# Message stage: period of the edge groups whose last two tiles are gathered on TensorE, and the lead of the key conversion

A Trainium2 kernel in raw Bass, reviewed for correctness before it was run.

## The reference

~~~python
import numpy as np
import jax
import jax.numpy as jnp
def _softmax(x, axis=-1):
    return jax.nn.softmax(x, axis=axis)
def _gelu(x):
    return jax.nn.gelu(x, approximate=True)
def _silu(x):
    return jax.nn.silu(x)
def _sigmoid(x):
    return jax.nn.sigmoid(x)
def _layernorm(x, axis=-1, eps=1e-05):
    m = jnp.mean(x, axis=axis, keepdims=True)
    v = jnp.var(x, axis=axis, keepdims=True)
    return (x - m) / jnp.sqrt(v + eps)
def _scatter_add(tgt, idx, src, axis=0):
    return tgt.at[idx].add(src)
def _segment_sum(src, seg, n):
    return jax.ops.segment_sum(src, seg, n)
kernel_name = 'mk_gnn_preln_d4_gnn_r32_286106'
def setup_inputs(seed: int=0):
    np.random.seed(seed)
    _w = jnp.asarray
    def _rec_inputs():
        import jax
        import jax.numpy as jnp
        _gk = jax.random.key(seed)
        x = -0.000202 + 1 * jax.random.normal(jax.random.fold_in(_gk, 1), (3125, 64), jnp.float32)
        _s = jax.random.randint(jax.random.fold_in(_gk, 2), (50000,), 0, 3125, jnp.int32)
        _d = jax.random.randint(jax.random.fold_in(_gk, 3), (50000,), 0, 3125, jnp.int32)
        _loop = jnp.arange(3125, dtype=jnp.int32)
        src = jnp.concatenate([_s, _d, _loop])
        dst = jnp.concatenate([_d, _s, _loop])
        _o = jnp.argsort(dst, stable=True)
        src = src[_o]
        dst = dst[_o]
        edge_attr_32 = 0.000283511 + 1.00007 * jax.random.normal(jax.random.fold_in(_gk, 12), (103125, 32), jnp.float32)
        edge_attr_64 = -2.25437e-05 + 0.999858 * jax.random.normal(jax.random.fold_in(_gk, 13), (103125, 64), jnp.float32)
        edge_weight = jax.random.uniform(jax.random.fold_in(_gk, 15), (103125,), jnp.float32, 0.0, 0.999999)
        return (x, src, dst, edge_attr_32, edge_attr_64, edge_weight)
    x, src, dst, edge_attr_32, edge_attr_64, edge_weight = _rec_inputs()
    def _L0_gnn_setup():
        import jax, jax.numpy as jnp
        import numpy as np
        N_NODES = 3125
        N_EDGES = 50000
        D = 64
        K = 10
        ALPHA = 0.1
        key = jax.random.key(seed)
        kx, kw, kb, ks, kd = jax.random.split(key, 5)
        x = jax.random.normal(kx, (N_NODES, D), dtype=jnp.float32)
        lim = 1.0 / np.sqrt(D)
        W = jax.random.uniform(kw, (D, D), minval=-lim, maxval=lim, dtype=jnp.float32)
        b = jax.random.uniform(kb, (D,), minval=-lim, maxval=lim, dtype=jnp.float32)
        src = jax.random.randint(ks, (N_EDGES,), 0, N_NODES, dtype=jnp.int32)
        dst = jax.random.randint(kd, (N_EDGES,), 0, N_NODES, dtype=jnp.int32)
        return {'x': x, 'W': W, 'b': b, 'src': src, 'dst': dst}
    _L0_gnn_all = _L0_gnn_setup()
    _L0_gnn_in = {k: v for k, v in _L0_gnn_all.items() if k in ('W', 'b')}
    del _L0_gnn_all
    def _L1_gnn_setup():
        import jax, jax.numpy as jnp
        import numpy as np
        N_NODES = 3125
        N_EDGES = 50000
        D = 64
        def _gcn_norm(edge_index, edge_weight, n):
            src = jnp.concatenate([edge_index[0], jnp.arange(n, dtype=edge_index.dtype)])
            dst = jnp.concatenate([edge_index[1], jnp.arange(n, dtype=edge_index.dtype)])
            w = jnp.concatenate([edge_weight, jnp.ones((n,), edge_weight.dtype)])
            deg = jax.ops.segment_sum(w, dst, num_segments=n)
            dinv = jnp.where(deg > 0, jax.lax.rsqrt(deg), 0.0)
            norm = dinv[src] * w * dinv[dst]
            return (src, dst, norm)
        def _gcn_conv(x, W, b, src, dst, norm, n):
            h = x @ W
            msg = h[src] * norm[:, None]
            out = jax.ops.segment_sum(msg, dst, num_segments=n)
            return out + b
        key = jax.random.key(seed)
        ks = jax.random.split(key, 9)
        x = jax.random.normal(ks[0], (N_NODES, D), dtype=jnp.float32)
        edge_index = jax.random.randint(ks[1], (2, N_EDGES), 0, N_NODES, dtype=jnp.int64)
        edge_attr = jax.random.uniform(ks[2], (N_EDGES,), dtype=jnp.float32)
        def glorot(k, din, dout):
            s = np.sqrt(6.0 / (din + dout)).astype(np.float32)
            return jax.random.uniform(k, (din, dout), jnp.float32, -s, s)
        return {'x': x, 'edge_index': edge_index, 'edge_attr': edge_attr, 'W1': glorot(ks[3], D, D), 'b1': jnp.zeros((D,), jnp.float32), 'W2': glorot(ks[4], D, D), 'b2': jnp.zeros((D,), jnp.float32), 'W3': glorot(ks[5], D, D), 'b3': jnp.zeros((D,), jnp.float32)}
    _L1_gnn_all = _L1_gnn_setup()
    _L1_gnn_in = {k: v for k, v in _L1_gnn_all.items() if k in ('W1', 'b1', 'W2', 'b2', 'W3', 'b3')}
    del _L1_gnn_all
    def _L2_gnn_setup():
        import math
        import jax, jax.numpy as jnp
        import numpy as np
        N_NODES = 50000
        N_EDGES = 18750
        IN_CH = 64
        HEADS = 2
        C = 64
        HC = HEADS * C
        EDGE_DIM = 32
        def _layernorm(x, g, b, eps=1e-05):
            m = jnp.mean(x, axis=-1, keepdims=True)
            v = jnp.mean(jnp.square(x - m), axis=-1, keepdims=True)
            return (x - m) / jnp.sqrt(v + eps) * g + b
        key = jax.random.key(seed)
        ks = jax.random.split(key, 12)
        s = 0.05
        return {'x': jax.random.normal(ks[0], (N_NODES, IN_CH), jnp.float32), 'edge_index': jax.random.randint(ks[1], (2, N_EDGES), 0, N_NODES, dtype=jnp.int64), 'edge_attr': jax.random.normal(ks[2], (N_EDGES, EDGE_DIM), jnp.float32), 'Wq': s * jax.random.normal(ks[3], (IN_CH, HC), jnp.float32), 'bq': jnp.zeros((HC,), jnp.float32), 'Wk': s * jax.random.normal(ks[4], (IN_CH, HC), jnp.float32), 'bk': jnp.zeros((HC,), jnp.float32), 'Wv': s * jax.random.normal(ks[5], (IN_CH, HC), jnp.float32), 'bv': jnp.zeros((HC,), jnp.float32), 'We': s * jax.random.normal(ks[6], (EDGE_DIM, HC), jnp.float32), 'Wp': s * jax.random.normal(ks[7], (HC, IN_CH), jnp.float32), 'bp': jnp.zeros((IN_CH,), jnp.float32), 'ln1_g': jnp.ones((IN_CH,), jnp.float32), 'ln1_b': jnp.zeros((IN_CH,), jnp.float32), 'ln2_g': jnp.ones((IN_CH,), jnp.float32), 'ln2_b': jnp.zeros((IN_CH,), jnp.float32), 'W1': s * jax.random.normal(ks[8], (IN_CH, IN_CH), jnp.float32), 'b1': jnp.zeros((IN_CH,), jnp.float32), 'W2': s * jax.random.normal(ks[9], (IN_CH, IN_CH), jnp.float32), 'b2': jnp.zeros((IN_CH,), jnp.float32)}
    _L2_gnn_all = _L2_gnn_setup()
    _L2_gnn_in = {k: v for k, v in _L2_gnn_all.items() if k in ('Wq', 'bq', 'Wk', 'bk', 'Wv', 'bv', 'We', 'Wp', 'bp', 'ln1_g', 'ln1_b', 'ln2_g', 'ln2_b', 'W1', 'b1', 'W2', 'b2')}
    del _L2_gnn_all
    def _L3_gnn_setup():
        import jax, jax.numpy as jnp
        import numpy as np
        N_NODES = 3125
        N_EDGES = 31250
        D_H = 64
        D_E = 64
        D_M = 64
        D_O = 64
        key = jax.random.key(seed)
        ks = jax.random.split(key, 8)
        hid = jax.random.normal(ks[0], (N_NODES, D_H), dtype=jnp.float32)
        edge_feat = jax.random.normal(ks[1], (N_EDGES, D_E), dtype=jnp.float32)
        src = jax.random.randint(ks[2], (N_EDGES,), 0, N_NODES)
        dst = jax.random.randint(ks[3], (N_EDGES,), 0, N_NODES)
        W1 = jax.random.normal(ks[4], (D_E + D_H, D_M), dtype=jnp.float32) * (1.0 / np.sqrt(D_E + D_H))
        b1 = jnp.zeros((D_M,), dtype=jnp.float32)
        W2 = jax.random.normal(ks[5], (D_M + D_H, D_O), dtype=jnp.float32) * (1.0 / np.sqrt(D_M + D_H))
        b2 = jnp.zeros((D_O,), dtype=jnp.float32)
        return {'hid': hid, 'edge_feat': edge_feat, 'src': src, 'dst': dst, 'W1': W1, 'b1': b1, 'W2': W2, 'b2': b2}
    _L3_gnn_all = _L3_gnn_setup()
    _L3_gnn_in = {k: v for k, v in _L3_gnn_all.items() if k in ('W1', 'b1', 'W2', 'b2')}
    del _L3_gnn_all
    return {'x': x, 'src': src, 'dst': dst, 'edge_attr_32': edge_attr_32, 'edge_attr_64': edge_attr_64, 'edge_weight': edge_weight, 'L0_gnn_W': _L0_gnn_in['W'], 'L0_gnn_b': _L0_gnn_in['b'], 'L1_gnn_W1': _L1_gnn_in['W1'], 'L1_gnn_b1': _L1_gnn_in['b1'], 'L1_gnn_W2': _L1_gnn_in['W2'], 'L1_gnn_b2': _L1_gnn_in['b2'], 'L1_gnn_W3': _L1_gnn_in['W3'], 'L1_gnn_b3': _L1_gnn_in['b3'], 'L2_gnn_Wq': _L2_gnn_in['Wq'], 'L2_gnn_bq': _L2_gnn_in['bq'], 'L2_gnn_Wk': _L2_gnn_in['Wk'], 'L2_gnn_bk': _L2_gnn_in['bk'], 'L2_gnn_Wv': _L2_gnn_in['Wv'], 'L2_gnn_bv': _L2_gnn_in['bv'], 'L2_gnn_We': _L2_gnn_in['We'], 'L2_gnn_Wp': _L2_gnn_in['Wp'], 'L2_gnn_bp': _L2_gnn_in['bp'], 'L2_gnn_ln1_g': _L2_gnn_in['ln1_g'], 'L2_gnn_ln1_b': _L2_gnn_in['ln1_b'], 'L2_gnn_ln2_g': _L2_gnn_in['ln2_g'], 'L2_gnn_ln2_b': _L2_gnn_in['ln2_b'], 'L2_gnn_W1': _L2_gnn_in['W1'], 'L2_gnn_b1': _L2_gnn_in['b1'], 'L2_gnn_W2': _L2_gnn_in['W2'], 'L2_gnn_b2': _L2_gnn_in['b2'], 'L3_gnn_W1': _L3_gnn_in['W1'], 'L3_gnn_b1': _L3_gnn_in['b1'], 'L3_gnn_W2': _L3_gnn_in['W2'], 'L3_gnn_b2': _L3_gnn_in['b2']}
def reference(x, src, dst, edge_attr_32, edge_attr_64, edge_weight, L0_gnn_W, L0_gnn_b, L1_gnn_W1, L1_gnn_b1, L1_gnn_W2, L1_gnn_b2, L1_gnn_W3, L1_gnn_b3, L2_gnn_Wq, L2_gnn_bq, L2_gnn_Wk, L2_gnn_bk, L2_gnn_Wv, L2_gnn_bv, L2_gnn_We, L2_gnn_Wp, L2_gnn_bp, L2_gnn_ln1_g, L2_gnn_ln1_b, L2_gnn_ln2_g, L2_gnn_ln2_b, L2_gnn_W1, L2_gnn_b1, L2_gnn_W2, L2_gnn_b2, L3_gnn_W1, L3_gnn_b1, L3_gnn_W2, L3_gnn_b2):
    import jax
    import jax.numpy as jnp
    def _L0_gnn_ref(x, W, b, src, dst):
        import jax, jax.numpy as jnp
        import numpy as np
        N_NODES = 3125
        N_EDGES = 50000
        D = 64
        K = 10
        ALPHA = 0.1
        h0 = x @ W + b
        ones = jnp.ones((src.shape[0],), dtype=x.dtype)
        deg_out = jax.ops.segment_sum(ones, src, num_segments=N_NODES)
        deg_in = jax.ops.segment_sum(ones, dst, num_segments=N_NODES)
        norm_src = jnp.where(deg_out > 0, jax.lax.rsqrt(jnp.maximum(deg_out, 1.0)), 0.0)[:, None]
        norm_dst = jnp.where(deg_in > 0, jax.lax.rsqrt(jnp.maximum(deg_in, 1.0)), 0.0)[:, None]
        h = h0
        for _ in range(K):
            msg = (h * norm_src)[src]
            agg = jax.ops.segment_sum(msg, dst, num_segments=N_NODES)
            h = (1.0 - ALPHA) * (agg * norm_dst) + ALPHA * h0
        return h
    def _L1_gnn_ref(x, edge_index, edge_attr, W1, b1, W2, b2, W3, b3):
        import jax, jax.numpy as jnp
        import numpy as np
        N_NODES = 3125
        N_EDGES = 50000
        D = 64
        def _gcn_norm(edge_index, edge_weight, n):
            src = jnp.concatenate([edge_index[0], jnp.arange(n, dtype=edge_index.dtype)])
            dst = jnp.concatenate([edge_index[1], jnp.arange(n, dtype=edge_index.dtype)])
            w = jnp.concatenate([edge_weight, jnp.ones((n,), edge_weight.dtype)])
            deg = jax.ops.segment_sum(w, dst, num_segments=n)
            dinv = jnp.where(deg > 0, jax.lax.rsqrt(deg), 0.0)
            norm = dinv[src] * w * dinv[dst]
            return (src, dst, norm)
        def _gcn_conv(x, W, b, src, dst, norm, n):
            h = x @ W
            msg = h[src] * norm[:, None]
            out = jax.ops.segment_sum(msg, dst, num_segments=n)
            return out + b
        n = x.shape[0]
        src, dst, norm = _gcn_norm(edge_index, edge_attr, n)
        h = jax.nn.relu(_gcn_conv(x, W1, b1, src, dst, norm, n))
        h = jax.nn.relu(_gcn_conv(h, W2, b2, src, dst, norm, n))
        return _gcn_conv(h, W3, b3, src, dst, norm, n)
    def _L2_gnn_ref(x, edge_index, edge_attr, Wq, bq, Wk, bk, Wv, bv, We, Wp, bp, ln1_g, ln1_b, ln2_g, ln2_b, W1, b1, W2, b2):
        import math
        import jax, jax.numpy as jnp
        import numpy as np
        N_NODES = 50000
        N_EDGES = 18750
        IN_CH = 64
        HEADS = 2
        C = 64
        HC = HEADS * C
        EDGE_DIM = 32
        def _layernorm(x, g, b, eps=1e-05):
            m = jnp.mean(x, axis=-1, keepdims=True)
            v = jnp.mean(jnp.square(x - m), axis=-1, keepdims=True)
            return (x - m) / jnp.sqrt(v + eps) * g + b
        n = x.shape[0]
        residual = x
        h = _layernorm(x, ln1_g, ln1_b)
        q = (h @ Wq + bq).reshape(n, HEADS, C)
        k = (h @ Wk + bk).reshape(n, HEADS, C)
        v = (h @ Wv + bv).reshape(n, HEADS, C)
        src, tgt = (edge_index[0], edge_index[1])
        e = (edge_attr @ We).reshape(-1, HEADS, C)
        qi = q[tgt]
        kj = k[src] + e
        vj = v[src] + e
        alpha = jnp.sum(qi * kj, axis=-1) / math.sqrt(C)
        amax = jax.ops.segment_max(alpha, tgt, num_segments=n)
        ex = jnp.exp(alpha - amax[tgt])
        den = jax.ops.segment_sum(ex, tgt, num_segments=n)
        a = ex / (den[tgt] + 1e-08)
        agg = jax.ops.segment_sum(a[:, :, None] * vj, tgt, num_segments=n)
        out = agg.reshape(n, HC) @ Wp + bp
        out = out + residual
        res2 = out
        o = _layernorm(out, ln2_g, ln2_b)
        o = jax.nn.gelu(o @ W1 + b1, approximate=False) @ W2 + b2
        return o + res2
    def _L3_gnn_ref(hid, edge_feat, src, dst, W1, b1, W2, b2):
        import jax, jax.numpy as jnp
        import numpy as np
        N_NODES = 3125
        N_EDGES = 31250
        D_H = 64
        D_E = 64
        D_M = 64
        D_O = 64
        edge_in = jnp.concatenate([edge_feat, hid[src]], axis=1)
        msg = jax.nn.relu(edge_in @ W1 + b1)
        msg_sum = jax.ops.segment_sum(msg, dst, num_segments=N_NODES)
        cnt = jax.ops.segment_sum(jnp.ones((msg.shape[0],), dtype=msg.dtype), dst, num_segments=N_NODES)
        reduced = msg_sum / jnp.maximum(cnt, 1.0)[:, None]
        node_in = jnp.concatenate([reduced, hid], axis=1)
        return jax.nn.relu(node_in @ W2 + b2)
    edge_index = jnp.stack([src, dst])
    h = jnp.maximum(_layernorm(x, axis=-1), 0.0)
    x = x + _L0_gnn_ref(h, L0_gnn_W, L0_gnn_b, src, dst)
    h = jnp.maximum(_layernorm(x, axis=-1), 0.0)
    x = x + _L1_gnn_ref(h, edge_index, edge_weight, L1_gnn_W1, L1_gnn_b1, L1_gnn_W2, L1_gnn_b2, L1_gnn_W3, L1_gnn_b3)
    h = jnp.maximum(_layernorm(x, axis=-1), 0.0)
    x = x + _L2_gnn_ref(h, edge_index, edge_attr_32, L2_gnn_Wq, L2_gnn_bq, L2_gnn_Wk, L2_gnn_bk, L2_gnn_Wv, L2_gnn_bv, L2_gnn_We, L2_gnn_Wp, L2_gnn_bp, L2_gnn_ln1_g, L2_gnn_ln1_b, L2_gnn_ln2_g, L2_gnn_ln2_b, L2_gnn_W1, L2_gnn_b1, L2_gnn_W2, L2_gnn_b2)
    h = jnp.maximum(_layernorm(x, axis=-1), 0.0)
    x = x + _L3_gnn_ref(h, edge_attr_64, src, dst, L3_gnn_W1, L3_gnn_b1, L3_gnn_W2, L3_gnn_b2)
    return x
_drawn_inputs = setup_inputs
def setup_inputs(seed=0):
    import zlib
    import numpy as np
    out = dict(_drawn_inputs(seed))
    spreads = {'L1_gnn_b1': (0.0, 0.1),
     'L1_gnn_b2': (0.0, 0.1),
     'L1_gnn_b3': (0.0, 0.1),
     'L2_gnn_bq': (0.0, 0.8),
     'L2_gnn_bk': (0.0, 2.0),
     'L2_gnn_bv': (0.0, 0.341),
     'L2_gnn_bp': (0.0, 0.1),
     'L2_gnn_ln1_g': (1.0, 0.6),
     'L2_gnn_ln1_b': (0.0, 0.8),
     'L2_gnn_ln2_g': (1.0, 0.6),
     'L2_gnn_ln2_b': (0.0, 2.0),
     'L2_gnn_b1': (0.0, 0.662),
     'L2_gnn_b2': (0.0, 0.1),
     'L3_gnn_b1': (0.0, 0.639),
     'L3_gnn_b2': (0.0, 0.29)}
    factors = {'edge_attr_32': 3.4,
     'edge_weight': 7.327,
     'L2_gnn_Wq': 7.382,
     'L2_gnn_Wk': 8.0,
     'L2_gnn_We': 3.3,
     'edge_attr_64': 3.729}
    for name, (base, spread) in spreads.items():
        noise = np.random.default_rng([zlib.crc32(name.encode()), seed]).standard_normal(out[name].shape)
        drawn = base * np.exp(spread * noise) if base else spread * noise
        out[name] = jnp.asarray(drawn.astype(out[name].dtype))
    for name, factor in factors.items():
        out[name] = (out[name] * factor).astype(out[name].dtype)
    return out
~~~

## The kernel before

This version passed the check below.

Parts that the change does not touch are left out, as marked.

~~~python
from contextlib import ExitStack
import numpy as np
import concourse.bass as bass
from concourse import mybir
F32 = mybir.dt.float32
F16 = mybir.dt.float16
BF16 = mybir.dt.bfloat16
I32 = mybir.dt.int32
I16 = mybir.dt.int16
ALU = mybir.AluOpType
ACT = mybir.ActivationFunctionType
X = mybir.AxisListType.X
XY = mybir.AxisListType.XY
P = 128
NODES = 3125
EDGES = 103125
D = 64
NCH = 25
NPAD = NCH * P
HOPS = 10
ALPHA = 0.1
EPS = 1e-5
TE = 256
T1 = -(-EDGES // TE)
EPAD = T1 * TE
BW = 16
J1 = -(-NODES // BW)
NDST = J1 * BW
BCOL = NCH * BW
TB = 128
T0 = EPAD // TB
BB = 8
# ... lines 33 to 35 left out
TP = 10
NBATCH = -(-V0 // TP)
GV = 5
VT = NBATCH * TP
LEG = 2 * TP
NLEG = VT // LEG
WALK = LEG + LEG // GV
WALK_AT = 6160
BOUNDED = "the table is written from values that are clamped when it is made"
CW = NCH * BB
CAW = CW + NCH + 1
BANKS = 8
ROW, COL, CHUNK, WHI, WLO = range(5)
VISW = 640
BD = 64
J2 = NDST // BD
JN = 2 * NCH
JPAD = 64
V2 = T1 + J2 - 1
V2P = 460
DC = 512
GROUP = DC // P
WDOWN = 2.0 ** -10
NDC = -(-NDST // DC)
ENDS = 32
PLACES = {"block": (64, 0), "slot": (96, VISW // 4)}
WALK_ROWS = (0, 32, 64)
R = 8
RT = 64
ROW_HOLDS = VISW // 2
LEG2 = 8
FAR = 1 << 20
# ... lines 68 to 81 left out
class Mem:
    def __init__(self, nc, ctx):
        sb = lambda name, shape, dt: ctx.enter_context(nc.sbuf_tensor(name, shape, dt))
# ... lines 85 to 96 left out
        self.PS = ctx.enter_context(nc.psum_tensor("banks", [P, 8, 512], F32))
        self.PB = [self.PS[:, i, :] for i in range(8)]
        sem = lambda n: ctx.enter_context(nc.semaphore(n))
# ... lines 100 to 133 left out
def stage_tables(nc, m, last0, last, dst, src, edges):
# ... lines 135 to 137 left out
    with ExitStack() as ctx:
        sem = lambda n: ctx.enter_context(nc.semaphore(n))
# ... lines 140 to 147 left out
        for C, K, T, shift, chunk, banks, tbank in ((C0, K1, T0, 3, 320, 0, 0), (C1, K2, T1, 6, 256, 4, 7)):
            VP = K * P
            schemes.append(dict(
                C=C, VP=VP, K=K, T=T, shift=shift, chunk=chunk, banks=banks, tbank=tbank, lastI=take(C).bitcast(I32), blkI=take(C).bitcast(I32),
# ... lines 152 to 336 left out
def stage_build(nc, m, aw):
    with ExitStack() as ctx:
        sem = lambda n: ctx.enter_context(nc.semaphore(n))
# ... lines 340 to 462 left out
LO = 2048.0
HSCALE = 16.0
BLOCKS = P // BW
NPAIRS = HOPS // 2
SUMMED = 5 * BLOCKS
# ... lines 468 to 470 left out
SUMMED_LAST = J1 - SUMMED * (NPAIRS - 1)
NG = -(-NCH // GROUP)
SUMMING = 5
DEGREES_AT = (4, 6, 9, 11, 13)
# ... lines 475 to 491 left out
class Linear:
    def __init__(self, nc, ctx, name, m, bufs, cin, cout, banks=(0, 1, 2, 3), more=(), after=None):
        if after:
            self.turned, self.copied, self.done, self.taken, self.base = after.turned, after.copied, after.done, after.taken, after.base + NG
        else:
            sem = lambda n: ctx.enter_context(nc.semaphore(f"{name}_{n}"))
# ... lines 498 to 539 left out
def stage_layer0_start(nc, m, x, wt, bias):
    with ExitStack() as ctx:
        sem = lambda n: ctx.enter_context(nc.semaphore(n))
# ... lines 543 to 654 left out
def stage_layer0_hops(nc, m, x, aw, halves):
    with ExitStack() as ctx:
        sem = lambda n: ctx.enter_context(nc.semaphore(n))
# ... lines 658 to 686 left out
        deg_taken = sem("hop_deg_taken")
        summed_in = lambda pair: SUMMED_LAST if isinstance(pair, int) and pair == NPAIRS - 1 else SUMMED
        block = ctx.enter_context(nc.Block())
        @block.tensor
        def _(pe):
# ... lines 692 to 701 left out
            def degrees(pair, q, first=False):
                pe.wait_ge(reduced, pair * SUMMED + min(BLOCKS * (q + 1), summed_in(pair)))
                if q == 0 and not first:
                    pe.wait_ge(deg_taken, pair)
                pe.matmul(m.PB[5][:, q:q + 1], part[q % 2], one, start=True, stop=True).then_inc(deg_done, 1)
            def hop(t, k, pair, first=False):
                for c in range(NDC):
                    for a in range(NCH):
                        if c == 0 and a % GROUP == 0 and not first:
                            pe.wait_ge(mixed, NDC * (t - 1) + a // GROUP + 1)
                        ins = pe.matmul(m.PB[c % 4][:, 0:width(c)], z[k][:, a, :, :], counts[:, a, c * DC:c * DC + width(c)],
# ... lines 713 to 716 left out
                    at = NDC * k + c
                    if at == 0 and pair:
                        degrees(pair - 1, 4)
                    if at in DEGREES_AT[0:4] or at in DEGREES_AT and pair == NPAIRS - 1:
                        degrees(pair, DEGREES_AT.index(at), pair == 0)
                back(t, NDC - 1)
            pe.wait_ge(s_one, 1)
# ... lines 724 to 731 left out
        def _(act):
            def high(pair, i):
                act.wait_ge(w_landed[i % 4], pair * (16 * SUMMED // 4) + 16 * (i // 4 + 1))
                if i % 2 == 0 and (not isinstance(pair, int) or pair or i >= 4):
                    act.wait_ge(stored[i // 2 % 2], pair * (16 * SUMMED // 4) + 16 * (i // 4))
                to = split[i // 2 % 2][:, 0, :, i % 2 * BW:(i % 2 + 1) * BW]
# ... lines 738 to 783 left out
        def _(dve):
            def reduce(pair, i):
                q, r = divmod(i, BLOCKS)
                fixed = isinstance(pair, int)
                dve.wait_ge(w_landed[i % 4], pair * (16 * SUMMED // 4) + 16 * (i // 4 + 1))
                if r == 0 and (q >= 2 or not fixed or pair):
                    dve.wait_ge(deg_done, pair * 5 + (q - 1 if q else 0))
                dve.tensor_reduce(part[q % 2][:, r * BW:(r + 1) * BW], ring[i % 4].rearrange("p (a w) -> p w a", a=NCH),
# ... lines 792 to 840 left out
def stage_layer1(nc, m, halves, wts, biases, g1, b1, keep, at_in, we, wq, wk, wv, wp, bq, bk, bv):
    with ExitStack() as ctx:
        sem = lambda n: ctx.enter_context(nc.semaphore(n))
        BP = 2 * BW
# ... lines 845 to 850 left out
        STREAM = NDC - 2
        ORDER = (0, 1, STREAM, 2, NDC - 1, 3, 4)
# ... lines 853 to 872 left out
        def _(sp):
# ... lines 874 to 882 left out
            for n in range(2, 3 * STREAM):
                l, c = divmod(n - 2, STREAM)
                sp.wait_ge(prod_done, l * NDC + ORDER.index(c) + 1)
                load(n // STREAM, n % STREAM)
        @block.tensor
        def _(pe):
            def product(l, c):
                u = l * NDC + ORDER.index(c)
                n = width(c)
                pe.wait_ge(m.w_landed[buffer(l, c)], filled(l, c))
# ... lines 893 to 895 left out
                for a in range(NCH):
                    if c == ORDER[0] and a % GROUP == 0:
                        pe.wait_ge(s_z, l * NG + a // GROUP + 1)
                    for s in range(2):
                        pe.matmul(out, z[l % 2][:, a, :, :], st[buffer(l, c)][:, 0:n // BP, s, a * BP:(a + 1) * BP],
                                  start=(a == 0 and s == 0), stop=False)
                for i in range(-(-n // P)):
                    k = min(P, n - i * P)
# ... lines 904 to 906 left out
            def back(l, c):
                u = l * NDC + ORDER.index(c)
                pe.wait_ge(copied, u + 1)
                if u >= 2:
# ... lines 911 to 916 left out
            for l in range(3):
                for i, c in enumerate(ORDER):
                    product(l, c)
                    if l == 0 and i == 0:
                        pe.wait_ge(s_in, 176)
                    if i:
# ... lines 923 to 964 left out
        def _(dve):
# ... lines 966 to 991 left out
            for u in range(3 * NDC):
# ... lines 993 to 1006 left out
                else:
# ... lines 1008 to 1015 left out
                    chain(dve.tensor_tensor(zc, zc, along(b_norm, g), ALU.add))
                if l < 2 and c == ORDER[-1]:
                    dve.wait_ge(mixed, u + 1)
                    dve.tensor_reduce(gm, maxima, op=ALU.max, axis=X).then_inc(m.max_in, 1)
                    halve(l + 1)
HEADS = 2
WEIGHTS_IN = 15 * 16
HC = HEADS * D
DE = 32
XW = D + DE + 1
ONE = D + DE
MW = D + 1
BIG = 1e30
LOW = 1e20
# ... lines 1030 to 1055 left out
CENTER = NODES // 2
AG = 16
AHOT = 8
TURN_AHEAD = 2
MASK_AHEAD = 4
P_BEHIND = 3
SUM_BEHIND = 5
PICK_AHEAD = 4
KEPT_LOADS, STREAM_LOADS = 16 * (J1 // 4 + 1), 16 * (J1 // 4 + 8)
def picked(t):
    return t >= AG and t % AG >= AG - 2 and t - t % AG + AG <= T1
FETCHED = [t for t in range(T1) if not picked(t)]
PICKS = [t for t in range(0, T1, AG) if picked(t + AG - 2)]
# ... lines 1069 to 1079 left out
def stage_attend_tables(nc, m, keep, s_in, x_out, q_out, w_in, w1, w2, w3, bp, bb2, b3, g2, b2, b1, x_t, q_t):
    with ExitStack() as ctx:
        sem = lambda n: ctx.enter_context(nc.semaphore(n))
# ... lines 1083 to 1209 left out
def stage_attend(nc, m, keep, x_out, q_out, ea, ea_t, src, x_t, q_t):
    with ExitStack() as ctx:
        sem = lambda n: ctx.enter_context(nc.semaphore(n))
# ... lines 1213 to 1219 left out
        XF = take(RT * TE).rearrange("p (t e) -> p t e", t=RT)
# ... lines 1221 to 1225 left out
        PT = [home(TE) for home in (take,) * 2 + (more,) * 2]
# ... lines 1227 to 1256 left out
        def _(sp):
            own = Walk(nc, m, "block", mybir.EngineType.SP)
            for v in range(V2):
                if v < T1:
# ... lines 1261 to 1267 left out
                    if v + PICK_AHEAD in PICKS:
                        q = PICKS.index(v + PICK_AHEAD)
                        wait(sp, key_ready, q)
                        edges = src[(v + PICK_AHEAD + AG - 2) * TE:(v + PICK_AHEAD + AG) * TE]
# ... lines 1272 to 1288 left out
        def _(pe):
            pe.wait_ge(init, 1)
            own = Walk(nc, m, "slot", mybir.EngineType.PE)
            for i in range(-TURN_AHEAD, V2 + SUM_BEHIND):
                t, u = i + TURN_AHEAD, i - P_BEHIND
                if u < V2:
                    wait(pe, copied, t - 1)
                if t < T1 and picked(t):
                    q = PICKS.index(t - t % AG)
                    e = (t % AG - (AG - 2)) * TE
                    pe.wait_ge(m.landed_e[t % R], landed(t))
# ... lines 1300 to 1338 left out
                if 0 <= v < V2:
                    slot = own.of(v)
                    pe.wait_ge(copied, step_of_weights(v))
                    if t < T1 and picked(t):
                        pe.wait_ge(copied, step_of_tile(t))
                    wait(pe, acc_ready, v - 1)
# ... lines 1345 to 1349 left out
        def _(act):
            for i in range(-TURN_AHEAD, V2 + P_BEHIND):
# ... lines 1352 to 1371 left out
                if i + PICK_AHEAD + 3 in PICKS:
                    q = PICKS.index(i + PICK_AHEAD + 3)
                    act.wait_ge(key_landed, STREAM_LOADS + 16 * (q + 1))
                    act.wait_ge(init, 2)
                    wait(act, hot_ready, NCH * q)
                    nc.scalar.activation(key, keyI, ACT.Identity, bias=down).then_inc(key_ready, 1)
                if i - (AG - 2 - PICK_AHEAD) in PICKS:
                    t = i - (AG - 2 - PICK_AHEAD)
                    q = PICKS.index(t)
                    act.wait_ge(hot_used, NCH * (q + 1))
                    if q:
# ... lines 1383 to 1449 left out
def stage_nodes(nc, m, keep, g_t):
    with ExitStack() as ctx:
        sem = lambda n: ctx.enter_context(nc.semaphore(n))
# ... lines 1453 to 1472 left out
        NQ = -(-JN // 4)
# ... lines 1474 to 1493 left out
        def _(pe):
# ... lines 1495 to 1512 left out
            for i in range(-1, NG + 4):
# ... lines 1514 to 1526 left out
                if 0 <= i - 1 < NG:
                    g = i - 1
                    pe.wait_ge(t_copied, g + 1)
                    wait(pe, gelu_done, g)
                    n, rows = len(twos(g)) * P, min(len(chunks(g)), 2) * D
                    pe.matmul(psW[0:rows, 0:n], w_1[0:rows, 0:rows], tT[g % 2][0:rows, 0:n], start=True, stop=True).then_inc(w1_done, 1)
                if i + 1 < NG and 2 * (i + 1) + 1 < NQ:
                    turn_sums(2 * (i + 1) + 1)
                if 0 <= i - 3 < NG:
                    g = i - 3
                    pe.wait_ge(x_copied, g + 1)
                    wait(pe, g_ready, g)
                    product(psG, xT[g % 2], w_3, g, True).then_inc(w3_done, 1)
                if 0 <= i - 1 < NG:
                    g = i - 1
                    pe.wait_ge(gelu_done, g + 1)
                    product(sums(g), uT[g % 2], w_2, g, False).then_inc(w2_done, 1)
                if i + 1 < NG:
                    g = i + 1
                    if g >= 3:
                        pe.wait_ge(var_ready, second_var(g - 3))
                    for q in quads(g):
                        pe.wait_ge(a_copied, q + 1)
                        for k in range(len(quad(q))):
                            at = (q % 2) * P + (k // 2) * D
                            to = sums(g)[(k % 2) * BD:(k % 2 + 1) * BD, at:at + D]
                            for hd in range(HEADS):
                                ins = pe.matmul(to, aT[q % 2][0:XW, k * P + hd * BD:k * P + (hd + 1) * BD], w_out[:, hd * D:(hd + 1) * D],
                                                start=(q == 2 * g and k < 2 and hd == 0), stop=(hd == 1), skip_group_check=True)
                        ins.then_inc(a_done, 1)
        @block.scalar
        def _(act):
            stds = 0
            def turned(q):
                act.wait_ge(a_turned, q + 1)
                wait(act, a_done, q - 1)
                n = len(quad(q)) * P
                nc.scalar.copy(aT[q % 2][0:XW, 0:n], psA[0:XW, 0:n]).then_inc(a_copied, 1)
            for i in range(-1, NG + 4):
                if 0 <= i - 3 < NG:
                    g = i - 3
                    n, rows = len(twos(g)) * P, min(len(chunks(g)), 2) * D
                    act.wait_ge(x_turned, g + 1)
                    wait(act, w3_done, g - 1)
                    nc.scalar.activation(xT[g % 2][0:rows, 0:n], psX[0:rows, 0:n], ACT.Relu).then_inc(x_copied, 1)
                if 0 <= i - 1 < NG:
                    g = i - 1
                    n, rows = len(twos(g)) * P, min(len(chunks(g)), 2) * D
                    act.wait_ge(t_turned, g + 1)
                    wait(act, w1_done, g)
                    nc.scalar.copy(tT[g % 2][0:rows, 0:n], psT[0:rows, 0:n]).then_inc(t_copied, 1)
                if i + 1 < NG:
                    turned(2 * (i + 1))
                if 0 <= i - 1 < NG:
                    g = i - 1
                    n, rows = len(twos(g)) * P, min(len(chunks(g)), 2) * D
                    act.wait_ge(w1_done, g + 2)
                    wait(act, w2_done, g - 1)
                    nc.scalar.activation(uT[g % 2][0:rows, 0:n], psW[0:rows, 0:n], ACT.Gelu, bias=b1_c[0:rows, :]).then_inc(gelu_done, 1)
                if i + 1 < NG and 2 * (i + 1) + 1 < NQ:
                    turned(2 * (i + 1) + 1)
                for g, (_, var) in ((i, stats[0]), (i - 2, stats[1])):
                    if 0 <= g < NG:
                        stds += 1
                        act.wait_ge(var_ready, stds)
                        v = of_group(var, g)
                        nc.scalar.sqrt(v, v).then_inc(std_ready, 1)
        @block.vector
        def _(dve):
            chain = m.dve_step.on(dve)
            def weigh(g):
                part = acc[:, 2 * GROUP * g:2 * GROUP * g + 2 * len(chunks(g)), :]
                r = rden[:, 2 * GROUP * g:2 * GROUP * g + 2 * len(chunks(g))]
                dve.tensor_tensor(part, part, spread(r, XW), ALU.mult).then_inc(den, 1)
            def center(g, out, x, stat):
                mean, var = (of_group(v, g) for v in stat)
                chain(dve.tensor_reduce(mean, x, op=ALU.add, axis=X))
                chain(dve.tensor_scalar(mean, mean, 1.0 / D, None, ALU.mult))
                chain(dve.tensor_tensor(out, x, spread(mean, D), ALU.subtract))
                chain(dve.tensor_tensor(of_group(u, g), out, out, ALU.mult))
                chain(dve.tensor_reduce(var, of_group(u, g), op=ALU.add, axis=X))
                dve.tensor_scalar(var, var, 1.0 / D, EPS, ALU.mult, ALU.add).then_inc(var_ready, 1)
            def norm(g, out, stat, std, ready):
                var = of_group(stat[1], g)
                dve.wait_ge(std_ready, std)
                chain(dve.reciprocal(var, var))
                dve.tensor_tensor(out, out, spread(var, D), ALU.mult).then_inc(ready, 1)
            chain(dve.tensor_scalar(rden, acc[:, :, ONE], 1e-8, None, ALU.add))
            chain(dve.reciprocal(rden, rden))
            weigh(0)
            weigh(1)
            dve.wait_ge(w1_done, 1)
            dve.tensor_tensor(b1_c, b1_c, psW[:, 0:1], ALU.add)
            chain(dve.tensor_scalar(w_1, w_1, g2_c, None, ALU.mult))
            for i in range(NG + 4):
                if i < NG:
                    g = i
                    dve.wait_ge(a_done, min(NQ, 2 * g + 2))
                    chain(dve.tensor_tensor(of_group(u, g), wide(sums(g), g), of_group(h, g), ALU.add))
                    center(g, of_group(t, g), of_group(u, g), stats[0])
                if 0 <= i - 2 < NG:
                    g = i - 2
                    dve.wait_ge(w2_done, g + 1)
                    chain(dve.tensor_tensor(of_group(xs, g), wide(sums(g), g), of_group(xs, g), ALU.add))
                    center(g, of_group(h, g), of_group(xs, g), stats[1])
                if i + 2 < NG:
                    weigh(i + 2)
                if i < NG:
                    norm(i, of_group(t, i), stats[0], first_var(i), t_ready)
                if 0 <= i - 2 < NG:
                    norm(i - 2, of_group(h, i - 2), stats[1], second_var(i - 2), x_ready)
                if 0 <= i - 3 < NG:
                    g = i - 3
                    dve.wait_ge(w3_done, g + 1)
                    dve.tensor_tensor(of_group(gt, g), wide(psG, g), along(b3_s, len(chunks(g))), ALU.add).then_inc(g_ready, 1)
GP = 7
HOT = 32
def on_pe(t):
    return t >= GP and t % GP >= GP - 2 and t - t % GP + GP <= T1
def pool_tiles(t):
    return sum(not on_pe(u) for u in range(t))
def chains():
    return [t for t in range(0, T1, GP) if on_pe(t + GP - 2)]
def chunks_of_step(i):
    return [(q, a) for q, t in enumerate(chains()) for u in range(GP) if i == t - 5 + u for a in range(u * NCH // GP, (u + 1) * NCH // GP)]
def stage_messages(nc, m, keep, w1, w_out, b_out, o_in, ef_t, src, g_t):
    with ExitStack() as ctx:
        sem = lambda n: ctx.enter_context(nc.semaphore(n))
        take = Take(m.big)
        halves = lambda a: a.rearrange("p (s c) -> p s c", s=2)
        acc = keep["acc3"]
        take.at = keep["end"]
        gt = take(NCH * D)
        w_e = take(P)
        w_s = take(P)
        G = [halves(take(2 * D)) for _ in range(R)]
        ef = [take(P) for _ in range(R)]
        M = take(RT * 2 * MW).rearrange("p (t s c) -> p t s c", t=RT, s=2)
        oh = [halves(take(2 * BD)) for _ in range(4)]
        away = [halves(take(2 * BD)) for _ in range(2)]
        T = [halves(take(2 * D)) for _ in range(4)]
        table = take(NCH * D).bitcast(F16).rearrange("p (a s d) -> p a s d", a=NCH, s=2)
        comb = take(D // 2).bitcast(F16)
        hot = [take(TE).bitcast(F16) for _ in range(HOT)]
        keyI = [take(2 * TE).bitcast(I32) for _ in range(2)]
        key = [take(TE).bitcast(F16) for _ in range(2)]
        hT = [take(TE).bitcast(F16) for _ in range(2)]
        down, downI = take(1), m.colsN[:, 7, 0:1].bitcast(I32)
        gmax, gtop, one_row = take(1), take(1, 1), take(P, 1)
        wexp = take(1).bitcast(I32)
        psM = [halves(m.PB[0][:, 0:2 * D]), halves(m.PB[1][:, 0:2 * D])]
        psA = [m.PB[2 + i][0:BD, 0:MW] for i in range(4)]
        psH = [m.PB[6], m.PB[7]]
        init = sem("ms_init"); s_in = sem("ms_in")
        added = sem("ms_added")
        m_done = sem("ms_M")
        m_ready = sem("ms_Ms")
        oh_ready = sem("ms_oh")
        away_ready = sem("ms_away")
        summed = sem("ms_A")
        acc_ready = sem("ms_acc")
        key_ready, hot_ready, hot_used, h_copied = m.key_ready, m.hot_ready, m.hot_used, m.h_copied
        Q0, N0 = len(PICKS), NCH * len(PICKS)
        s_max = sem("ms_max")
        block = ctx.enter_context(nc.Block())
        @block.sync
        def _(sp):
            sp.wait_ge(init, 1)
            for h in range(2):
                sp.dma_start(w_e[h * D:(h + 1) * D, h * D:(h + 1) * D], w1).then_inc(s_in, 16)
            for t in range(T1):
                if t == GP:
                    sp.dma_start(keep["w_o"][0:D, :], w_out[D:HC, :]).then_inc(o_in, 16)
                    sp.dma_start(keep["w_o"][D:P, :], w_out[0:D, :]).then_inc(o_in, 16)
                    sp.dma_start(keep["b_o"], b_out.partition_broadcast(P)).then_inc(o_in, 16)
                wait(sp, m_done, t - R + 1)
                sp.dma_start(ef[t % R], ef_t[t:t + 1, :, :].rearrange("t p e -> p (t e)")).then_inc(m.landed_e[t % R], 16)
                if t % GP == 0 and on_pe(t + 2 * GP - 2):
                    q = chains().index(t + GP)
                    wait(sp, key_ready, Q0 + q - 1)
                    edges = src[(t + 2 * GP - 2) * TE:(t + 2 * GP) * TE]
                    sp.dma_start(keyI[q % 2], edges.partition_broadcast(P)).then_inc(m.landed_q[q % 2], 16)
        @block.gpsimd
        def _(po):
            n = 0
            for t in range(T1):
                if on_pe(t):
                    continue
                wait(po, added, n - R + 1)
                for s in range(2):
                    po.indirect_dma_start(G[n % R][:, s, :], None, g_t.rearrange("a p c -> (a p) c"), bass.IndirectOffsetOnAxis(
                        ap=m.src2[:, s, t:t + 1], axis=0)).then_inc(m.landed_g[n % R], 16)
                n += 1
        @block.tensor
        def _(pe):
            pe.wait_ge(init, 1)
            pe.wait_ge(s_in, 32)
            own = Walk(nc, m, "slot", mybir.EngineType.PE)
            pe.wait_ge(s_max, 1)
            pe.transpose(m.PB[6][0:1, 0:P], gmax, m.ident[:, :]).then_inc(s_max, 1)
            pe.wait_ge(s_max, 3)
            pe.matmul(m.PB[7][:, 0:1], one_row, gtop, start=True, stop=True).then_inc(s_max, 1)
            for i in range(V2 + 2):
                t = i
                if t < T1:
                    pe.wait_ge(m.landed_e[t % R], before(t) + landed(t))
                    if t >= 2:
                        if on_pe(t - 2):
                            pe.wait_ge(m_ready, t - 1)
                        else:
                            pe.wait_ge(added, pool_tiles(t - 1))
                    both = psM[t % 2].rearrange("p s c -> p (s c)")
                    if on_pe(t):
                        q = chains().index(t - t % GP)
                        pe.wait_ge(h_copied, Q0 + q + 1)
                        pe.matmul(both, ef[t % R], w_s, start=True, stop=True)
                        for s in range(2):
                            e = (t % GP - (GP - 2)) * TE + s * P
                            ins = pe.matmul(psM[t % 2][:, s, :], hT[q % 2][:, e:e + P], comb, start=False, stop=True, skip_group_check=True)
                        ins.then_inc(m_done, 1)
                    else:
                        pe.matmul(both, ef[t % R], w_e, start=True, stop=True).then_inc(m_done, 1)
                for q, a in chunks_of_step(i):
                    n = q * NCH + a
                    if a == 0:
                        pe.wait_ge(s_max, 5)
                        wait(pe, h_copied, Q0 + q - 1)
                    pe.wait_ge(hot_ready, N0 + n + 1)
                    pe.matmul(psH[q % 2], table[:, a, :, :].rearrange("p s d -> p (s d)"), hot[n % HOT],
                              start=(a == 0), stop=(a == NCH - 1)).then_inc(hot_used, 1)
                v = i - 2
                if v >= 0:
                    slot = own.of(v)
                    pe.wait_ge(m_ready, min(v + 1, T1))
                    pe.wait_ge(oh_ready, v + 1)
                    wait(pe, acc_ready, v - 3)
                    for s in range(2):
                        ins = pe.matmul(psA[v % 4], oh[v % 4][:, s, :], M[:, bass.ds(slot, 1), s, :].rearrange("p t c -> p (t c)"),
                                        start=(s == 0), stop=(s == 1))
                    ins.then_inc(summed, 1)
        @block.scalar
        def _(act):
            act.wait_ge(init, 1)
            for i in range(-2, V2):
                t = i
                if t % GP == 0 and on_pe(t + 2 * GP - 2):
                    q = chains().index(t + GP)
                    act.wait_ge(m.landed_q[q % 2], -(-(V2 - q % 2) // R) * 16 + 16 * (q // 2 + 1))
                    wait(act, hot_ready, N0 + NCH * (q - 1))
                    nc.scalar.activation(key[q % 2], keyI[q % 2], ACT.Identity, bias=down).then_inc(key_ready, 1)
                if on_pe(t + 2) and t % GP == GP - 4:
                    q = chains().index(t - t % GP)
                    act.wait_ge(hot_used, N0 + NCH * (q + 1))
                    wait(act, m_done, t - 2 * GP + 4)
                    nc.scalar.copy(hT[q % 2], psH[q % 2]).then_inc(h_copied, 1)
                if 0 <= t < T1:
                    wait(act, summed, t - RT + J2)
                    if on_pe(t):
                        act.wait_ge(m_done, t + 1)
                        act.wait_ge(s_max, 5)
                        ins = nc.scalar.activation(M[:, t % RT, :, 0:D], psM[t % 2], ACT.Relu, scale=m.unscale)
                    else:
                        act.wait_ge(added, pool_tiles(t + 1))
                        ins = nc.scalar.activation(M[:, t % RT, :, 0:D], T[pool_tiles(t) % 4], ACT.Relu)
                    ins.then_inc(m_ready, 1)
                v = i + 1
                if 0 <= v < V2:
                    wait(act, oh_ready, v - 1)
                    for s in range(2):
                        ins = nc.scalar.activation(away[v % 2][:, s, :], m.iotaH[:, 0:BD], ACT.Abs, bias=m.rel2[:, s, v:v + 1], scale=-1.0)
                    ins.then_inc(away_ready, 1)
                v = i
                if 0 <= v < V2:
                    act.wait_ge(away_ready, v + 1)
                    wait(act, summed, v - 3)
                    nc.scalar.activation(oh[v % 4], away[v % 2], ACT.Relu, bias=1.0, scale=-1.0).then_inc(oh_ready, 1)
        @block.vector
        def _(dve):
            chain = m.dve_step.on(dve)
            dve.tensor_copy(down, downI)
            dve.memset(w_e, 0.0)
            dve.memset(one_row, 1.0)
            dve.memset(M[:, :, :, D:], 1.0).then_inc(init, 1)
            dve.tensor_reduce(gmax, gt, op=ALU.max, axis=X, apply_absolute_value=True).then_inc(s_max, 1)
            chain(dve.memset(acc, 0.0))
            dve.tensor_copy(comb[0:D, :], m.ident[0:D, 0:D])
            chain(dve.tensor_copy(comb[D:P, :], m.ident[D:P, D:P]))
            dve.wait_ge(s_max, 2)
            dve.tensor_reduce(gtop, m.PB[6][0:1, 0:P], op=ALU.max, axis=X).then_inc(s_max, 1)
            own = Walk(nc, m, "block", mybir.EngineType.DVE)
            def split():
                dve.wait_ge(s_max, 4)
                gall = m.PB[7][:, 0:1]
                dve.wait_ge(s_in, 32)
                chain(dve.tensor_copy(gmax, gall))
                chain(dve.tensor_scalar(wexp, gmax.bitcast(I32), 0x7F800000, None, ALU.bitwise_and))
                chain(dve.tensor_scalar(wexp, wexp, float(87 << 23), None, ALU.max))
                chain(dve.tensor_scalar(m.scale.bitcast(I32), wexp, -1.0, float(268 << 23), ALU.mult, ALU.add))
                chain(dve.tensor_scalar(m.unscale.bitcast(I32), wexp, -float(14 << 23), None, ALU.add))
                dve.tensor_scalar(w_s, w_e, m.scale, None, ALU.mult)
                chain(dve.tensor_scalar(gt, gt, m.scale, None, ALU.mult))
                wide = gt.rearrange("p (a d) -> p a d", a=NCH)
                chain(dve.tensor_copy(table[:, :, 0, :], wide))
                dve.tensor_tensor(table[:, :, 1, :], wide, table[:, :, 0, :], ALU.subtract).then_inc(s_max, 1)
            for i in range(-1, V2 + 3):
                if i == 3:
                    split()
                t = i
                if 0 <= t < T1 and not on_pe(t):
                    n = pool_tiles(t)
                    dve.wait_ge(m_done, t + 1)
                    dve.wait_ge(m.landed_g[n % R], 2 * gathers_before(n) + landed(n, 2))
                    if n >= 4:
                        dve.wait_ge(m_ready, [u for u in range(t) if not on_pe(u)][-4] + 1)
                    dve.tensor_tensor(T[n % 4], psM[t % 2], G[n % R], ALU.add).then_inc(added, 1)
                for q, a in chunks_of_step(i + 2):
                    n = q * NCH + a
                    if a == 0:
                        dve.wait_ge(key_ready, Q0 + q + 1)
                    wait(dve, hot_used, N0 + n - HOT + 1 if n >= HOT else 0)
                    dve.tensor_scalar(hot[n % HOT], key[q % 2], float(P * a - CENTER), None, ALU.is_equal).then_inc(hot_ready, 1)
                v = i - 3
                if v >= 0:
                    dve.wait_ge(summed, v + 1)
                    wait(dve, acc_ready, v)
                    a = acc[:, bass.ds(own.of(v), 1), :].rearrange("p j c -> p (j c)")
                    dve.tensor_tensor(a, a, psA[v % 4], ALU.add).then_inc(acc_ready, 1)
def stage_output(nc, m, keep, o_in, out):
    with ExitStack() as ctx:
        sem = lambda n: ctx.enter_context(nc.semaphore(n))
        take = Take(m.big)
        take.at = keep["end"]
        acc = keep["acc3"][:, 0:JN]
        rcnt = take(JN, BD)
        w_o, b_s = keep["w_o"], keep["b_o"]
        bufs = [take(DC) for _ in range(2)]
        xs, h, t = (m.node(i) for i in (0, 3, 2))
        psT, psO = [m.PB[0], m.PB[1]], [m.PB[2], m.PB[3]]
        rows = sem("o_rows"); turned = sem("o_turned"); copied = sem("o_copied"); done = sem("o_done"); taken = sem("o_taken")
        s_res = sem("o_res"); s_out = sem("o_out")
        nodes_in = lambda g: len(chunks(g)) * P
        block = ctx.enter_context(nc.Block())
        @block.sync
        def _(sp):
            full = NODES // P
            for g in range(NG):
                sp.wait_ge(s_res, g + 1)
                a = g * GROUP
                if a < full:
                    sp.dma_start(out[a * P:(a + GROUP) * P, :].rearrange("(a p) d -> p a d", p=P), xs[:, a:a + GROUP, :]).then_inc(s_out, 16)
                else:
                    sp.dma_start(out[full * P:NODES, :], xs[0:NODES - full * P, full, :]).then_inc(s_out, 16)
            sp.wait_ge(s_out, 16 * NG)
        @block.tensor
        def _(pe):
            pe.wait_ge(o_in, 48)
            for g in range(NG + 1):
                if g < NG:
                    wait(pe, copied, g - 1)
                    for k, a in enumerate(chunks(g)):
                        pe.transpose(psT[g % 2][0:D, k * P:(k + 1) * P], h[:, a, :], m.ident[:, :])
                    pe.wait_ge(rows, g + 1)
# ... lines 1889 to 1929 left out
def build(nc, last0, last, x, src, dst, edges, ea, ea_t, ef, L0_gnn_W, L0_gnn_b, L1_gnn_W1, L1_gnn_b1, L1_gnn_W2, L1_gnn_b2, L1_gnn_W3,
# ... lines 1931 to 1933 left out
    with ExitStack() as ctx:
        m = Mem(nc, ctx)
        sem = lambda n: ctx.enter_context(nc.semaphore(n))
        at_in, w_in, x_out, q_out = sem("at_in"), sem("nd_in"), sem("at_x_out"), sem("at_q_out")
        o_in = sem("o_in")
        scratch = lambda name, shape: nc.dram_tensor(name, shape, F32, kind="Internal").ap()
        aw = scratch("weights_dense", [J1, P, BCOL])
        halves = nc.dram_tensor("weights_halves", [J1 // 2, P, 4 * BCOL], F16, kind="Internal").ap()
# ... lines 1942 to 1965 left out
WEIGHTS = ("L0_gnn_W", "L0_gnn_b", "L1_gnn_W1", "L1_gnn_b1", "L1_gnn_W2", "L1_gnn_b2", "L1_gnn_W3", "L1_gnn_b3", "L2_gnn_Wq",
# ... lines 1967 to 1969 left out
def kernel(**inputs):
# ... lines 1971 to 1989 left out
    args = {k: nc.dram_tensor(f"in_{k}", v.shape, mybir.dt.from_np(v.dtype), kind="ExternalInput").ap() for k, v in arrays.items()}
    out = nc.dram_tensor("out_x", (NODES, D), F32, kind="ExternalOutput").ap()
# ... lines 1992 to 1995 left out
~~~

## The change

The message stage splits edge tiles between two gather paths. Most tiles fetch node rows by indirect DMA on GpSimd, while the last two tiles of every group of `GP` get theirs from a chain of one-hot matmuls on TensorE. The change shortens the group from 7 tiles to 6, so a third of the tiles leave the slower GpSimd path instead of two sevenths. ScalarE's conversion of the index row to f16 is now placed by its own constant, `KEY_AHEAD = 8` steps before the group starts, so the keys are ready when VectorE begins the one-hot comparisons.

~~~diff
--- before.py
+++ after.py
@@ -1638,10 +1638,11 @@
                 if 0 <= i - 3 < NG:
                     g = i - 3
                     dve.wait_ge(w3_done, g + 1)
                     dve.tensor_tensor(of_group(gt, g), wide(psG, g), along(b3_s, len(chunks(g))), ALU.add).then_inc(g_ready, 1)
-GP = 7
+GP = 6
 HOT = 32
+KEY_AHEAD = 8
 def on_pe(t):
     return t >= GP and t % GP >= GP - 2 and t - t % GP + GP <= T1
 def pool_tiles(t):
     return sum(not on_pe(u) for u in range(t))
@@ -1768,10 +1769,10 @@
         def _(act):
             act.wait_ge(init, 1)
             for i in range(-2, V2):
                 t = i
-                if t % GP == 0 and on_pe(t + 2 * GP - 2):
-                    q = chains().index(t + GP)
+                if i + KEY_AHEAD in chains():
+                    q = chains().index(i + KEY_AHEAD)
                     act.wait_ge(m.landed_q[q % 2], -(-(V2 - q % 2) // R) * 16 + 16 * (q // 2 + 1))
                     wait(act, hot_ready, N0 + NCH * (q - 1))
                     nc.scalar.activation(key[q % 2], keyI[q % 2], ACT.Identity, bias=down).then_inc(key_ready, 1)
                 if on_pe(t + 2) and t % GP == GP - 4:
~~~

## The check

The check is the build for the chip, then a run in the instruction-level simulator with its race detector on. The run must end, and the outputs must be finite and agree with the reference within bounds. The ways it can end:

A. it passes
B. a data race: two accesses to the same memory (SBUF, PSUM or DRAM) that nothing orders, a PSUM bank conflict among them
C. a semaphore race: a wait that different increments can meet, or an increment or clear that is not ordered with a wait and can change what the wait sees
D. deadlock or hang: instructions wait on each other for ever, whether the build finds the cycle, the simulator stops, or the run times out
E. NaN or inf turns up in an output or on the way
F. wrong values: finite, but they differ from the reference by more than the check allows
G. a read of memory that was never written or still holds another tile's data, or an access out of bounds
H. the build refuses the kernel: no space, an operand or instruction that the hardware rules do not allow, or a check of the builder such as low-precision accumulation
I. the chip stops the program with an error

## The review, before the run

Numbers used: T1 = 403, J2 = 49, V2 = 451, R = 8, NCH = 25. With `GP = 6`, `chains()` is 6, 12, ..., 396 (66 chains), and the TensorE tiles of chain c are c+4 and c+5. `chunks_of_step` puts a chain's 25 chunks on steps c-5 to c. Neighbouring chains do not overlap.

**Start of the stage: least trust.** The one-hot matmuls read `table`, which `split()` fills. On TensorE the first chunk of each chain runs `pe.wait_ge(s_max, 5)`. The five increments of `s_max` are the `gmax` reduce, the transpose, the `gtop` reduce, the `one_row` matmul and the last instruction of `split()`. VectorE calls `split()` only at `if i == 3`, after finishing its steps -1 to 2.

- Before: the first chain is 7, so its first chunk is at TensorE step 2. A step issues its product first, so tile 2's product raises `m_done` to 3 and TensorE then stops for `s_max`. VectorE step 2 needs `dve.wait_ge(m_done, t + 1)` = 3, passes, and reaches `split()`. There is no slack.
- After: the first chain is 6, so its first chunk is at step 6 - 5 + 0 = 1, with a = 0..3. TensorE issues the products of tiles 0 and 1, which brings `m_done` to 2. It then stops at `pe.wait_ge(s_max, 5)` with `s_max` at 4.
- VectorE step 0 needs `m_done` 1 and step 1 needs 2; both pass. At step 2, `on_pe(2)` is false because 2 < 6, so VectorE waits for `m_done` 3. Tile 2's product stands in TensorE's stream behind the blocked wait, and `split()` stands in VectorE's stream behind this one.

Neither wait can be met. `m_done` is raised only by TensorE's products, and the fifth `s_max` only by `split()`. The Trainium skill (Debugging Trainium Hangs) names an unsatisfiable set of semaphore waits as a cause of a hang, and this is one. Calling `split()` at step 2 would break this cycle.

**Key conversion.** The first chain needs ACT step 6 - 8 = -2, the first trip of `range(-2, V2)`. For chain c, ACT step c-8 waits for a load that SP issues at step c-6. SP then needs `m_done` of c-13, whose producers depend only on earlier ACT steps. `wait(act, hot_ready, N0 + NCH * (q - 1))` needs VectorE through step c-14. This adds no cycle. VectorE asks for the key of chain 6 at step -1 through `chunks_of_step(1)`, and ACT supplies it at -2.

**`keyI`, `key`.** Both have two buffers. SP waits `key_ready` at Q0+q-1, so chain q-2 is converted first. ACT waits for chain q-2's comparisons before overwriting `key`. Safe.

**`hot`.** The ring holds 32 and about 4.2 chunks run per step, so reuse comes almost eight steps later under the `hot_used` wait. Safe.

**`psH`, `hT`.** TensorE waits `h_copied` at Q0+q-1 before restarting a bank. ACT copies at step c+2, after the last chunk at step c and before use at c+4. Its `m_done` wait is c-6, which covers chain q-2's tiles c-8 and c-7. Safe.

**`psM`, `T`, `G`.** `pool_tiles` and `on_pe` follow the new period on every engine. The `added` and `m_ready` counts still match one increment per tile. Safe.

**Indices and space.** The index slice covers tiles c+4 and c+5, and the last chain ends at tile 401. No shape or allocation changes. No dtype or numeric step changes beyond which tiles take the split-f16 gather.

**Races and earlier stages.** The rings above keep their ordering waits, and the earlier stages shown do not use `GP`. The first failure should therefore be the stall at the opening of this stage.

Chances: A 3%, B 1%, C 1%, D 92%, E 0%, F 1%, G 1%, H 1%, I 0%.
Forecast: D.

## The result

The version deadlocked.

~~~text
DeadlockException: Deadlock detected!
simulate(): machine quiescent with 13 timeline(s) still parked — deadlock:
  core 0 I-74820: parked on SemWait { wait: SyncWait { sync_type: semaphore, id: 240, ant_name: Some("ms_M"), wait_mode: sem_ge_imm, wait_value: Some(3), wait_reg: None }, receive_overhead_ns: 0 }
  core 0 I-75799: parked on SemWait { wait: SyncWait { sync_type: semaphore, id: 239, ant_name: Some("ms_added"), wait_mode: sem_ge_imm, wait_value: Some(3), wait_reg: None }, receive_overhead_ns: 8 }
  core 0 I-77638: parked on SemWait { wait: SyncWait { sync_type: semaphore, id: 246, ant_name: Some("ms_max"), wait_mode: sem_ge_imm, wait_value: Some(5), wait_reg: None }, receive_overhead_ns: 12 }
  core 0 I-92223: parked on SemWait { wait: SyncWait { sync_type: semaphore, id: 239, ant_name: Some("ms_added"), wait_mode: sem_ge_imm, wait_value: Some(3), wait_reg: None }, receive_overhead_ns: 8 }
  core 0 I-92225: parked on DeviceAcquire { device: Engine { engine: Activation, component: WAIT_STAGE }, role: OTHER, parts: DeviceParts { mask: 65535, mode: 0 } }
  core 0 I-92226: parked on DeviceAcquire { device: Engine { engine: Activation, component: WAIT_STAGE }, role: OTHER, parts: DeviceParts { mask: 65535, mode: 0 } }
  core 0 I-92228: parked on DeviceAcquire { device: Engine { engine: Activation, component: WAIT_STAGE }, role: OTHER, parts: DeviceParts { mask: 65535, mode: 0 } }
  core 0 I-92230: parked on DeviceAcquire { device: Engine { engine: Activation, component: WAIT_STAGE }, role: OTHER, parts: DeviceParts { mask: 65535, mode: 0 } }
  core 0 I-92232: parked on DeviceAcquire { device: Engine { engine: Activation, component: WAIT_STAGE }, role: OTHER, parts: DeviceParts { mask: 65535, mode: 0 } }
  core 0 I-92233: parked on DeviceAcquire { device: Engine { engine: Activation, component: WAIT_STAGE }, role: OTHER, parts: DeviceParts { mask: 65535, mode: 0 } }
  core 0 I-92235: parked on DeviceAcquire { device: Engine { engine: Activation, component: WAIT_STAGE }, role: OTHER, parts: DeviceParts { mask: 65535, mode: 0 } }
  core 0 I-92237: parked on DeviceAcquire { device: Engine { engine: Activation, component: WAIT_STAGE }, role: OTHER, parts: DeviceParts { mask: 65535, mode: 0 } }
  core 0 I-96658: parked on SemWait { wait: SyncWait { sync_type: semaphore, id: 240, ant_name: Some("ms_M"), wait_mode: sem_ge_imm, wait_value: Some(3), wait_reg: None }, receive_overhead_ns: 11 }
  Core 0: PE waits for DVE, DVE waits for PE.
  The program has branches, so an instruction said to be still to come may never run.
[cut]
~~~

## The repair

A later version passed the same check. Against the failing version:

~~~diff
--- before.py
+++ after.py
@@ -1824,19 +1824,19 @@
                 chain(dve.tensor_scalar(wexp, wexp, float(87 << 23), None, ALU.max))
                 chain(dve.tensor_scalar(m.scale.bitcast(I32), wexp, -1.0, float(268 << 23), ALU.mult, ALU.add))
                 chain(dve.tensor_scalar(m.unscale.bitcast(I32), wexp, -float(14 << 23), None, ALU.add))
                 dve.tensor_scalar(w_s, w_e, m.scale, None, ALU.mult)
                 chain(dve.tensor_scalar(gt, gt, m.scale, None, ALU.mult))
                 wide = gt.rearrange("p (a d) -> p a d", a=NCH)
                 chain(dve.tensor_copy(table[:, :, 0, :], wide))
                 dve.tensor_tensor(table[:, :, 1, :], wide, table[:, :, 0, :], ALU.subtract).then_inc(s_max, 1)
             for i in range(-1, V2 + 3):
-                if i == 3:
+                if i == 2:
                     split()
                 t = i
                 if 0 <= t < T1 and not on_pe(t):
                     n = pool_tiles(t)
                     dve.wait_ge(m_done, t + 1)
                     dve.wait_ge(m.landed_g[n % R], 2 * gathers_before(n) + landed(n, 2))
                     if n >= 4:
                         dve.wait_ge(m_ready, [u for u in range(t) if not on_pe(u)][-4] + 1)
                     dve.tensor_tensor(T[n % 4], psM[t % 2], G[n % R], ALU.add).then_inc(added, 1)
~~~

## Why

**The lines.** TensorE, inside its step loop, runs the product of tile `t` first. It then runs the chunks of that step under `for q, a in chunks_of_step(i):`, and the first chunk of a chain executes `pe.wait_ge(s_max, 5)`. VectorE raises the fifth `s_max` only with the last instruction of `split()`, called at `if i == 3:`. Before that call it must finish its steps -1 to 2. At each of steps 0 to 2 it executes `dve.wait_ge(m_done, t + 1)`, because `on_pe` is false for tiles below `GP`.

**What the change moved.** The first chain starts at tile `GP`, and its first chunk falls on step `GP` - 5 from `i == t - 5 + u`.

- With 7, that is step 2. TensorE issues the products of tiles 0, 1 and 2 before it stops, so `m_done` reaches 3. VectorE finishes step 2 and enters `split()`.
- With 6, that is step 1. TensorE issues only the products of tiles 0 and 1, so `m_done` stops at 2.

**Waiter and holder in code order.** In TensorE's stream, `pe.wait_ge(s_max, 5)` of step 1 stands before the product of tile 2. In VectorE's stream, the wait for `m_done` at 3 in step 2 stands before `split()` in step 3. TensorE therefore waits for `split()`, and VectorE waits for the product of tile 2. The tool says the same: "PE waits for DVE, DVE waits for PE."

**The other parked waits.** They fit `m_done` = 2 (named `ms_M`) and `added` = 2.

- `ms_max` at 5 can only be TensorE's first chain. ScalarE's own wait for 5 comes first at tile 10, which it cannot have reached.
- `ms_M` at 3 appears twice. The possible waiters are VectorE at tile 2 and SP at tile 10, where `t - R + 1` is 3.
- `ms_added` at 3 appears twice. These are GpSimd at `n` = 10 and ScalarE at tile 2, where `pool_tiles(t + 1)` is 3. TensorE would ask for 3 only at its step 4.
- The remaining eight timelines stand at ScalarE's `WAIT_STAGE` and are held up behind it. Five semaphore waits and these eight make the 13.

SP, GpSimd and ScalarE are victims; the cycle has only two engines.

**The repair.** It is one line, `if i == 2:`. VectorE now calls `split()` after steps -1 to 1, which need `m_done` at no more than 2. Inside, `split()` waits for `s_max` at 4 and `s_in` at 32. TensorE raises the former before its loop, and SP's two weight loads give the latter. The fifth increment then frees TensorE, whose step 2 product gives VectorE its third `m_done`.

This is a cure: it restores an order that both engines can follow and removes no wait. To avoid this cycle, `split()` must stand no later than step `GP` - 4, which is 3 for a period of 7 and 2 for 6. The repair writes the 2 as a literal, so a period of 5 would break it again (not run).

**What has nothing to do with it.** `KEY_AHEAD` and the new place of the key conversion are not part of the cycle. ScalarE passed the first conversion, since it stands at tile 2. VectorE passed its `key_ready` wait in step -1, since it stands in step 2. The repair leaves these lines alone, and the version passed.

**Not settled.** The runs do not show whether a period of 6 needed the longer key lead, or what the change does to the time.

## On a chip

The cycle would hang a chip as well: each engine follows its own instruction stream, and both waits stand ahead of the increment that the other engine needs. This rests on the code and on the Trainium skill (Debugging Trainium Hangs), which lists an unsatisfiable set of semaphore waits as a cause of kernel hangs; no run on a chip is shown.

## The review in hindsight

The review was right, in both the letter and the cause. The step that decided it was putting numbers on the first trips: "its first chunk is at step 6 - 5 + 0 = 1", with "`m_done` to 2" and "`s_max` at 4", against VectorE's need for `m_done` 3 at step 2. The two waits it named are among the parked ones, and their engines are the two in the tool's summary line.

It also worked out the version before the change and found "There is no slack". That showed the hard-coded `if i == 3:` to be an exact limit for a period of 7. Its remark "Calling `split()` at step 2 would break this cycle" is the repair that passed.

It kept the key conversion apart and judged of it "This adds no cycle". The parked positions of ScalarE and VectorE bear that out for the first chain, and the pass after repair for the rest. No real flaw in the review shows in the evidence.

## What to carry to other kernels

When a period or lead constant changes, look for literals that were tuned to its old value, such as a one-time setup placed at a fixed trip of another engine's loop. Trace the first few trips of both engines in code order. For each wait, check that the producer's increment does not stand behind a wait on something the waiter issues later. Work out the slack in the passing version too: where it is zero, moving the waiter one trip earlier or the producer one trip later closes a cycle.
